# A change to a kernel

A Trainium2 kernel in raw Bass for eight cores. Each change is traced through the code before it is run; then its result is given, and at the end why.

## The inputs

From the reference program:

~~~python
kernel_name = 'mk_flamingo_gated_d1_seqx_r4_6cda47'
~~~

The reference program's inputs, by name, type and shape, before any split over the cores:

~~~text
x: float32 [16, 256, 512]
ctx_2048: float32 [16, 256, 512]
g_xattn: float32 [1]
g_ffn: float32 [1]
L0_xattn_time_decay: float32 [512]
L0_xattn_time_first: float32 [512]
L0_ffn_gate_w: float32 [8, 512]
L0_ffn_wd: float32 [8, 128, 512]
L0_ffn_bd: float32 [8, 128]
L0_ffn_wu: float32 [8, 512, 128]
L0_ffn_bu: float32 [8, 512]
L0_ffn_ws_d: float32 [128, 512]
L0_ffn_bs_d: float32 [128]
L0_ffn_ws_u: float32 [512, 128]
L0_ffn_bs_u: float32 [512]
~~~

## The kernel

This version passes the check below. Parts that the changes do not touch are left out, as marked.

~~~python
import numpy as np
import concourse.bass as bass
from concourse import mybir
from contextlib import ExitStack
B, T, C = 16, 256, 512
NE, BOT = 8, 128
P = 128
CORES = 8
ROWS = B * T // CORES
NT = ROWS // P
TILES_PER_SEQ = T // P
NC = C // P
NH = NE + 1
NG, PER_G = 3, 3
GROUP_H = PER_G * BOT
GROUP = [NE + GROUP_H, GROUP_H, GROUP_H]
GROUP_AT = [0, NC * GROUP[0], NC * (GROUP[0] + GROUP[1])]
WD_COLS = NC * sum(GROUP)
SLOT = P + 1
KB = 64
SPLIT_UP = 3
EPS = 1e-5
O_ID = 0
O_TD = O_ID + P
O_TF = O_TD + NC
O_GX = O_TF + NC
O_IOTA = O_GX + 2
N_SMALL = 160
AT_X = [0] + [C + N_SMALL + C + 2 * C * (t - 1) for t in range(1, NT)]
AT_SMALL = C
AT_CTX = [C + N_SMALL] + [AT_X[t] + C for t in range(1, NT)]
ROW = C + N_SMALL + C + 2 * C * (NT - 1)
def build(nc, rows, bias_up, bias_down, w_down, w_up, out):
    F32, F32R, U32 = mybir.dt.float32, mybir.dt.float32r, mybir.dt.uint32
    ACT = mybir.ActivationFunctionType
    ALU = mybir.AluOpType
    LN_EXP, GELU_TANH = "natural_log_exp_and_others", "gelu_and_others"
    out_d = out.rearrange("(t p) c -> t p c", p=P)
    stack = ExitStack()
    with stack:
        def sb(name, shape, dt=F32):
            return stack.enter_context(nc.sbuf_tensor(name, shape, dt))
        def ps(name, shape):
            return stack.enter_context(nc.psum_tensor(name, shape, F32))
        def sem(name):
            return stack.enter_context(nc.semaphore(name))
        wd_raw = sb("wd_raw", [P, WD_COLS])
        wu_raw = sb("wu_raw", [P, NH, C])
        wd_hi = sb("wd_hi", [P, WD_COLS], F32R)
        wd_lo = sb("wd_lo", [P, WD_COLS], F32R)
        wu_hi = sb("wu_hi", [P, NH, C], F32R)
        wu_lo = sb("wu_lo", [P, NH, C], F32R)
        bu_raw = sb("bu_raw", [KB, C])
        bu = sb("bu", [P, C], F32R)
        bd_raw = sb("bd_raw", [NH, BOT])
        bd_hi, bd_lo = sb("bd_hi", [NH, BOT], F32R), sb("bd_lo", [NH, BOT], F32R)
        bd = sb("bd", [P, sum(GROUP)], F32R)
        pm = sb("pm", [P, P], F32R)
        row = sb("row", [P, ROW])
        pk = sb("pk", [P, NT, C])
        identg = sb("identg", [P, P])
        nd = sb("nd", [P, 2, NC, 2, SLOT])
        decay_row = sb("decay_row", [P, NC, 2, SLOT])
        recip = sb("recip", [P, 2, NC, P])
        normed = sb("normed", [P, C])
        n_hi = sb("n_hi", [P, NC, P], F32R)
        n_lo = sb("n_lo", [P, NC, P], F32R)
        act_h = sb("act_h", [P, NG, PER_G, BOT])
        h_all = sb("h_all", [P, NH, P])
        h_hi = sb("h_hi", [P, NH, P], F32R)
        h_lo = sb("h_lo", [P, NH, P], F32R)
        combT = sb("combT", [P, P], F32R)
        rate, decay = sb("rate", [P, NC]), sb("decay", [P, NC])
        s_old, s_new = sb("s_old", [P, NC]), sb("s_new", [P, NC])
        e2g, tg = sb("e2g", [P, 2]), sb("tg", [P, 2])
        mhalf, minus1 = sb("mhalf", [P, 1]), sb("minus1", [P, 2])
        bn1, mv1 = sb("bn1", [P, NT, 6]), sb("mv1", [P, NT, 2])
        ve1, rs1, nm1 = sb("ve1", [P, NT]), sb("rs1", [P, NT]), sb("nm1", [P, NT])
        bn2, mv2 = sb("bn2", [P, NT + 1, 6]), sb("mv2", [P, NT, 2])
        ve2, rs2 = sb("ve2", [P, NT]), sb("rs2", [P, NT])
        lg, top = sb("lg", [P, NT, NE]), sb("top", [P, NT, 8])
        topi = sb("topi", [P, NT, 8], U32)
        gap, th = sb("gap", [P, NT]), sb("th", [P, NT])
        first, both = sb("first", [P, NT, NE]), sb("both", [P, NT, 2, NE])
        share = sb("share", [P, NT, NH])
        parts = sb("parts", [P, NT, 2, KB // 2], F32R)
        front_ps = ps("front_ps", [P, NC, 2, P])
        down_ps = ps("down_ps", [P, NG, C])
        hT_ps = ps("hT_ps", [P, 2, C])
        up_ps = ps("up_ps", [P, C])
# ... lines 91 to 93 left out
        def xs(t, a=0, b=C):
            return row[:, AT_X[t] + a:AT_X[t] + b]
        def cv(t, a=0, b=C):
            return row[:, AT_CTX[t] + a:AT_CTX[t] + b]
        def x1_half(h):
            return hT_ps[:, h, 0:C // 2]
        def normT_half(h):
            return down_ps[:, NG - 1 - h, 0:C // 2]
        def wd_at(w, g, c):
            at = GROUP_AT[g] + c * GROUP[g]
            return w[:, at:at + GROUP[g]]
        def wd_pair(w, g, half):
            at, n = GROUP_AT[g] + 2 * half * GROUP[g], 2 * GROUP[g]
            return w[:, at:at + n]
        def group_bias(g):
            at = sum(GROUP[:g])
            return bd[:, at:at + GROUP[g]]
        HALVES, WHOLE = [(0, 2), (2, NC)], [(0, NC)]
        PARTS = [HALVES] + [WHOLE] * (NT - 1)
        CUTS = [HALVES] * NT
        ENDS = [WHOLE] * (NT - 1) + [HALVES]
        def count_to(of, t, part=-1):
            before = sum(len(q) for q in of[:t])
            return before + (len(of[t]) if part < 0 else part + 1)
        def parts_to(t, part=-1):
            return count_to(PARTS, t, part)
        def cuts_to(t, part=-1):
            return count_to(CUTS, t, part)
        def ends_to(t, part=-1):
            return count_to(ENDS, t, part)
        ON_ACT = [1, 2, 2, None]
        def scaled_to(t, g):
            return sum(ON_ACT[u] != h for u in range(t + 1) for h in range(NG if u < t else g + 1))
        def low_to(t, g):
            return NG * (t - SPLIT_UP) + g + 1
        x0_in, small_in, bu_in, bd_in = sem("x0_in"), sem("small_in"), sem("bu_in"), sem("bd_in")
        rows_in = [sem(f"rows_in{t}") for t in range(1, NT)]
        wd_in = [sem(f"wd_in{g}") for g in range(NG)]
        wu_in = [sem(f"wu_in{g}") for g in range(NG)]
        out_done = [sem(f"out_done{t}") for t in range(NT)]
        wd_hi_done, wd_lo_done = [sem(f"wd_hi_done{g}") for g in range(NG)], sem("wd_lo_done")
        wd_lo_pool_done, wd_neg_done, wd_sum_done = sem("wd_lo_pool_done"), sem("wd_neg_done"), sem("wd_sum_done")
        wu_hi_done, wu_lo_done = sem("wu_hi_done"), sem("wu_lo_done")
        bu_zero, bu_hi_done, bu_done = sem("bu_zero"), sem("bu_hi_done"), sem("bu_done")
        bd_zero, bd_hi_done, bd_lo_done, bd_done = sem("bd_zero"), sem("bd_hi_done"), sem("bd_lo_done"), sem("bd_done")
        pm_done, comb_zero, parts_zero = sem("pm_done"), sem("comb_zero"), sem("parts_zero")
        u_split, e2g_done, tg_step, identg_done = sem("u_split"), sem("e2g_done"), sem("tg_step"), sem("identg_done")
        decay_step, scales_done = sem("decay_step"), sem("scales_done")
        decay_row_done = [sem(f"decay_row_done{half}") for half in range(2)]
        row_zero = sem("row_zero")
        mhalf_done, minus1_done, share0_done = sem("mhalf_done"), sem("minus1_done"), sem("share0_done")
        bn1_done, mv1_done, ve1_done = sem("bn1_done"), sem("mv1_done"), sem("ve1_done")
        rs1_done, nm1_done = sem("rs1_done"), sem("nm1_done")
        nm_step, nm1_pool_done = sem("nm_step"), sem("nm1_pool_done")
        p_done, pT_half = sem("p_done"), sem("pT_half")
        pv_done, pv_pool_done, pT_done = sem("pv_done"), sem("pv_pool_done"), sem("pT_done")
        sc_done, carry_done, scan_done, nd_done = sem("sc_done"), sem("carry_done"), sem("scan_done"), sem("nd_done")
        ln_done, r0_done, dr_done, r1_done = sem("ln_done"), sem("r0_done"), sem("dr_done"), sem("r1_done")
        y_done, yT_done, x1_done, x1_act_done = sem("y_done"), sem("yT_done"), sem("x1_done"), sem("x1_act_done")
        bn2_done, mv2_done, ve2_done = sem("bn2_done"), sem("mv2_done"), sem("ve2_done")
        rs2_done = sem("rs2_done")
        norm_done, normT_done = sem("norm_done"), sem("normT_done")
        n_hi_done, n_lo_done = sem("n_hi_done"), sem("n_lo_done")
        down_done, gate_step, th_done = sem("down_done"), sem("gate_step"), sem("th_done")
        parts_step, combT_sb = sem("parts_step"), sem("combT_sb")
        gelu_done, hT_done = sem("gelu_done"), sem("hT_done")
        scale_done, scale_act_done = sem("scale_done"), sem("scale_act_done")
        h_out_done, h_lo_done = sem("h_out_done"), sem("h_lo_done")
        up_done, fin_done = sem("up_done"), sem("fin_done")
        GS = 8
        block = stack.enter_context(nc.Block())
        @block.sync
        def _(sp):
            def load_rows(t):
                at = slice(AT_X[t], AT_X[t] + 2 * C)
                sp.dma_start(row[:, at], rows[:, at]).then_inc(rows_in[t - 1], 16)
            def load_down(g):
                at = slice(GROUP_AT[g], GROUP_AT[g] + NC * GROUP[g])
                sp.dma_start(wd_raw[:, at], w_down[:, at]).then_inc(wd_in[g], 16)
            def load_up(g):
                at = slice(PER_G * g, PER_G * (g + 1))
                sp.dma_start(wu_raw[:, at, :].rearrange("p n c -> p (n c)"),
                             w_up[:, PER_G * g * C:PER_G * (g + 1) * C]).then_inc(wu_in[g], 16)
            sp.dma_start(xs(0), rows[:, 0:C]).then_inc(x0_in, 16)
            at = slice(AT_SMALL, AT_CTX[0] + C)
            sp.dma_start(row[:, at], rows[:, at]).then_inc(small_in, 16)
            load_rows(1)
# ... lines 181 to 191 left out
            for t in range(NT):
                for part, (a, b) in enumerate(ENDS[t]):
                    at = slice(a * P, b * P)
                    sp.wait_ge(fin_done, ends_to(t, part))
                    sp.dma_start(out_d[t][:, at], xs(t, a * P, b * P)).then_inc(out_done[t], 16)
            for t in range(NT):
                sp.wait_ge(out_done[t], 16 * len(ENDS[t]))
        @block.tensor
        def _(pe):
            def keep_warm(n, w=ident):
                for _ in range(n):
                    nc.tensor.matmul(up_ps[:, 0:P], w, w, start=True, stop=True)
            def front_part(t, half, k):
                for c in (2 * half, 2 * half + 1):
                    src = pk[:, t, c * P:(c + 1) * P] if k == 1 else cv(t, c * P, (c + 1) * P)
                    last = nc.tensor.transpose(front_ps[:, c, k, :], src, ident)
                return last
            def transpose_first():
                for half in range(2):
                    pe.wait_ge(p_done, half + 1)
                    front_part(0, half, 1)
                    pe.wait_ge(pv_done, half + 1)
                    front_part(0, half, 0).then_inc(pT_done, 1)
            def transpose_front(t):
                if t == 1:
                    pe.wait_ge(pv_pool_done, 1)
                else:
                    pe.wait_ge(pv_done, t + 1)
                for half in range(2):
                    pe.wait_ge(nd_done, NC * (t - 1) + 2 * half + 2)
                    front_part(t, half, 1)
                    front_part(t, half, 0).then_inc(pT_done, 1)
            def place_x0():
                pe.wait_ge(x0_in, 16)
                for h in range(2):
                    nc.tensor.matmul(x1_half(h), ident, xs(0, h * C // 2, (h + 1) * C // 2), start=True, stop=False)
            def add_y0(h):
                pe.wait_ge(identg_done, 1)
                pe.wait_ge(y_done, h + 1)
                for i in range(2):
                    last = nc.tensor.matmul(hT_ps[:, h, i * P:(i + 1) * P], nd[:, 0, 2 * h + i, 0, 0:P], identg[:, :],
                                            start=False, stop=(i == 1))
                last.then_inc(yT_done, 1)
            def transpose_y(t):
                pe.wait_ge(gelu_done, NG * (t - 1) + 2)
                for part, (a, b) in enumerate(CUTS[t]):
                    pe.wait_ge(y_done, cuts_to(t, part))
                    for c in range(a, b):
                        last = nc.tensor.transpose(down_ps[:, 1, c * P:(c + 1) * P], nd[:, t % 2, c, 0, 0:P], ident)
                last.then_inc(yT_done, 1)
            def transpose_normed0(h):
                pe.wait_ge(norm_done, h + 1)
                for i in range(2):
                    c = 2 * h + i
                    last = nc.tensor.transpose(down_ps[:, NG - 1 - h, i * P:(i + 1) * P], normed[:, c * P:(c + 1) * P],
                                               ident)
                last.then_inc(normT_done, 1)
            def transpose_normed(t):
                pe.wait_ge(norm_done, parts_to(t))
                pe.wait_ge(gelu_done, NG * (t - 1) + 3)
                for c in range(NC):
                    last = nc.tensor.transpose(down_ps[:, 2, c * P:(c + 1) * P], normed[:, c * P:(c + 1) * P], ident)
                last.then_inc(normT_done, 1)
            def add_bias(g):
                nc.tensor.matmul(down_ps[:, g, 0:GROUP[g]], pm[:, :], group_bias(g), start=False, stop=True) \
                    .then_inc(down_done, 1)
            def down_high(t, g):
                acc = down_ps[:, g, 0:GROUP[g]]
                if t >= 1:
                    pe.wait_ge(gelu_done, NG * (t - 1) + g + 1)
                if g == 0 and t >= 1:
                    pe.wait_ge(gate_step, GS * (t - 1) + 1)
                if g == 1 and t >= 1:
                    pe.wait_ge(x1_done, t)
                if g == 2 or (g == 1 and t == 0):
                    pe.wait_ge(n_lo_done, parts_to(t))
                if t == 0:
                    pe.wait_ge(wd_hi_done[g], 2)
                for c in range(NC):
                    pe.wait_ge(n_hi_done, parts_to(t, c // 2 if len(PARTS[t]) > 1 else 0))
                    nc.tensor.matmul(acc, n_hi[:, c, :], wd_at(wd_hi, g, c), start=(c == 0), stop=False)
            def down_rest(t, g):
                acc = down_ps[:, g, 0:GROUP[g]]
                pe.wait_ge(n_lo_done, parts_to(t))
                for c in range(NC):
                    nc.tensor.matmul(acc, n_lo[:, c, :], wd_at(wd_hi, g, c), start=False, stop=False)
            def down_low(t, g):
                acc = down_ps[:, g, 0:GROUP[g]]
                for c in range(NC):
                    if g == NG - 1 and c == NC // 2:
                        transpose_h(t, 0)
                    if t == 0 and g == 0 and c == 0:
                        pe.wait_ge(wd_lo_pool_done, 1)
                    elif t == 0 and g < NG - 1:
                        pe.wait_ge(wd_lo_done, NC * g + c)
                    elif t == 0 and c == 0:
                        pe.wait_ge(wd_sum_done, 16)
                    nc.tensor.matmul(acc, n_hi[:, c, :], wd_at(wd_lo, g, c), start=False, stop=False)
                if t == 0 and g == 0:
                    pe.wait_ge(bd_done, 32)
                    pe.wait_ge(pm_done, 2)
                add_bias(g)
            def transpose_h(t, g):
                j = NG * t + g
                if ON_ACT[t] == g:
                    pe.wait_ge(scale_act_done, t + 1)
                else:
                    pe.wait_ge(scale_done, scaled_to(t, g))
                if j < 2:
                    pe.wait_ge(x1_act_done, j + 1)
                else:
                    pe.wait_ge(h_out_done, j - 1)
                    if (j - 2) // NG >= SPLIT_UP:
                        pe.wait_ge(h_lo_done, low_to((j - 2) // NG, (j - 2) % NG))
                for i in range(PER_G):
                    last = nc.tensor.transpose(hT_ps[:, j % 2, i * P:(i + 1) * P], act_h[:, g, i, :], ident)
                last.then_inc(hT_done, 1)
            def transpose_shares(t):
                pe.wait_ge(parts_step, 2 * t + 2)
                pe.wait_ge(h_out_done, NG * t + 1)
                if t >= SPLIT_UP:
                    pe.wait_ge(h_lo_done, low_to(t, 0))
                nc.tensor.transpose(hT_ps[0:KB, t % 2, GROUP_H:GROUP_H + P],
                                    parts[:, t, :, :].rearrange("p k e -> p (k e)").bitcast(F32),
                                    ident)
            def add_shares(t):
                pe.wait_ge(combT_sb, t + 1)
                if t == 0:
                    pe.wait_ge(bu_done, 1)
                nc.tensor.matmul(up_ps[:, :], combT[:, :], bu[:, :], start=False, stop=False)
            def up_plain(t, i):
                g = i // PER_G
                pe.wait_ge(h_out_done, NG * t + g + 1)
                if i == 0 and t >= 1:
                    pe.wait_ge(fin_done, t)
                if t == 0:
                    pe.wait_ge(wu_in[g], 16)
                if i == NH - 1:
                    add_shares(t)
                mm = nc.tensor.matmul(up_ps[:, :], h_all[:, i, :], wu_raw[:, i, :], start=(i == 0), stop=(i == NH - 1))
                if i % PER_G == PER_G - 1:
                    mm.then_inc(up_done, 1)
            def up(t, g):
# ... lines 335 to 341 left out
                for i in at:
                    nc.tensor.matmul(up_ps[:, :], h_hi[:, i, :], wu_hi[:, i, :], start=(i == 0), stop=False)
                pe.wait_ge(h_lo_done, low_to(t, g))
                for i in at:
                    nc.tensor.matmul(up_ps[:, :], h_lo[:, i, :], wu_hi[:, i, :], start=False, stop=False)
                if g == NG - 1:
                    add_shares(t)
                if t == SPLIT_UP:
                    pe.wait_ge(wu_lo_done, PER_G * (g + 1))
                for i in at:
                    last = nc.tensor.matmul(up_ps[:, :], h_hi[:, i, :], wu_lo[:, i, :], start=False,
                                            stop=(i == NH - 1))
                last.then_inc(up_done, 1)
            pe.wait_ge(parts_zero, 1)
            keep_warm(12, parts[:, 0:2, :, :].rearrange("p t k e -> p (t k e)").bitcast(F32))
            pe.wait_ge(small_in, 16)
            transpose_first()
            place_x0()
            keep_warm(20)
            transpose_front(1)
            add_y0(0)
            add_y0(1)
            keep_warm(7)
            transpose_normed0(0)
            transpose_normed0(1)
            down_high(0, 0)
            down_rest(0, 0)
            down_high(0, 1)
            down_low(0, 0)
            down_rest(0, 1)
            down_low(0, 1)
            down_high(0, 2)
            down_rest(0, 2)
            down_low(0, 2)
            transpose_h(0, 1)
            for t in range(NT):
                if t >= 1:
                    for g in range(NG):
                        down_high(t, g)
                        down_rest(t, g)
                        down_low(t, g)
                    transpose_h(t, 1)
                if t == 0:
                    for i in range(PER_G):
                        up_plain(t, i)
                    transpose_shares(t)
                    transpose_h(t, 2)
                    up_plain(t, 3)
                    up_plain(t, 4)
                    transpose_y(t + 1)
                    up_plain(t, 5)
# ... lines 393 to 396 left out
                    up_plain(t, 8)
                elif t < SPLIT_UP:
                    for i in range(PER_G + 1):
                        up_plain(t, i)
# ... lines 401 to 421 left out
        def _(act):
            def exp_k(t):
                if t == 0:
                    act.wait_ge(nm1_done, 1)
                else:
                    act.wait_ge(nm1_pool_done, t)
                for a, b in PARTS[t]:
                    nc.scalar.activation(pk[:, t, a * P:b * P], xs(t, a * P, b * P), ACT.Exp,
                                         bias=nm1[:, t:t + 1], scale=rs1[:, t:t + 1]).then_inc(p_done, 1)
            def decay_rows(half):
                at = slice(2 * half, 2 * half + 2)
                nc.scalar.activation(decay_row[:, at, :, 1:SLOT],
                                     decay[:, at].unsqueeze(2).unsqueeze(3).to_broadcast([P, 2, 2, P]),
                                     ACT.Copy).then_inc(decay_row_done[half], 1)
            def scan_copy(t, half):
                if t >= 2:
                    act.wait_ge(y_done, cuts_to(t - 2))
                    act.wait_ge(carry_done, t)
                act.wait_ge(pT_done, 2 * t + half + 1)
                for c in (2 * half, 2 * half + 1):
                    nc.scalar.activation(nd[:, t % 2, c, :, 1:SLOT], front_ps[:, c, :, :],
                                         ACT.Copy, scale=s_old[:, c:c + 1]).then_inc(sc_done, 1)
            def reciprocals(t, part):
                a, b = CUTS[t][part]
                act.wait_ge(nd_done, NC * t + b)
                if t >= 2:
                    act.wait_ge(y_done, cuts_to(t - 2))
                nc.scalar.activation(recip[:, t % 2, a:b, :], nd[:, t % 2, a:b, 1, 0:P], ACT.Ln).then_inc(ln_done, 1)
                act.wait_ge(ln_done, cuts_to(t, part))
                nc.scalar.activation(recip[:, t % 2, a:b, :], recip[:, t % 2, a:b, :], ACT.Exp,
                                     scale=-1.0).then_inc(r0_done, 1)
            def norm_hi(t):
                if t >= 1:
                    act.wait_ge(down_done, NG * t)
                for part, (a, b) in enumerate(PARTS[t]):
                    act.wait_ge(normT_done, parts_to(t, part))
                    src = normT_half(part) if t == 0 else down_ps[:, 2, :]
                    nc.scalar.activation(n_hi[:, a:b, :].rearrange("p c n -> p (c n)"), src,
                                         ACT.Copy).then_inc(n_hi_done, 1)
            def keep_x1():
                act.wait_ge(yT_done, 2)
                for h in range(2):
                    nc.scalar.activation(xs(0, h * C // 2, (h + 1) * C // 2), x1_half(h),
                                         ACT.Copy).then_inc(x1_act_done, 1)
            def gelu(t, g):
                j = NG * t + g
                act.wait_ge(down_done, j + 1)
                if t >= 1:
                    act.wait_ge(hT_done, j - NG + 1)
                if g == 0:
                    act.wait_ge(gate_step, GS * t + 1)
                at = GROUP[g] - GROUP_H
                nc.scalar.activation(act_h[:, g, :, :].rearrange("p i b -> p (i b)"), down_ps[:, g, at:at + GROUP_H],
                                     ACT.Gelu).then_inc(gelu_done, 1)
            def gate_tanh(t):
                act.wait_ge(gate_step, GS * t + 3)
                nc.scalar.activation(th[:, t:t + 1], gap[:, t:t + 1], ACT.Tanh, scale=-0.5).then_inc(th_done, 1)
            def h_out(t, g):
                j = NG * t + g
                act.wait_ge(hT_done, j + 1)
                to = h_all if t < SPLIT_UP else h_hi
                if t not in (0, SPLIT_UP):
                    act.wait_ge(up_done, j - NG + 1)
                nc.scalar.activation(to[:, PER_G * g:PER_G * (g + 1), :].rearrange("p i n -> p (i n)"),
                                     hT_ps[:, j % 2, 0:GROUP_H], ACT.Copy).then_inc(h_out_done, 1)
            def shares_copy(t):
                act.wait_ge(hT_done, NG * t + NG)
                if t >= 1:
                    act.wait_ge(up_done, NG * t)
                else:
                    act.wait_ge(comb_zero, 1)
                nc.scalar.activation(combT[0:KB, :], hT_ps[0:KB, t % 2, GROUP_H:GROUP_H + P],
                                     ACT.Copy).then_inc(combT_sb, 1)
            def down_high(g, half):
                act.wait_ge(wd_in[g], 16)
                nc.scalar.activation(wd_pair(wd_hi, g, half), wd_pair(wd_raw, g, half),
                                     ACT.Copy).then_inc(wd_hi_done[g], 1)
            def down_negate(g, half):
                act.wait_ge(wd_in[g], 16)
                nc.scalar.activation(wd_pair(wd_lo, g, half), wd_pair(wd_raw, g, half),
                                     ACT.Copy, scale=-1.0).then_inc(wd_neg_done, 1)
            def scale_h(t, g):
                j = NG * t + g
                act.wait_ge(gelu_done, j + 1)
                act.wait_ge(gate_step, GS * t + GS)
                for i in range(PER_G):
                    e = PER_G * g + i
                    last = nc.scalar.activation(act_h[:, g, i, :], act_h[:, g, i, :], ACT.Copy,
                                                scale=share[:, t, e:e + 1])
                last.then_inc(scale_act_done, 1)
            def up_high(i):
                act.wait_ge(wu_in[i // PER_G], 16)
                nc.scalar.activation(wu_hi[:, i, :], wu_raw[:, i, :], ACT.Copy).then_inc(wu_hi_done, 1)
            nc.scalar.preload_act_table_set(LN_EXP)
            act.wait_ge(small_in, 16)
# ... lines 517 to 520 left out
            exp_k(0)
            act.wait_ge(u_split, 2)
            nc.scalar.activation(s_old[:, :], s_old[:, :], ACT.Exp, scale=-1.0).then_inc(scales_done, 1)
            act.wait_ge(scales_done, 1)
            scan_copy(0, 0)
            nc.scalar.activation(s_new[:, :], s_new[:, :], ACT.Exp).then_inc(scales_done, 1)
            scan_copy(0, 1)
            decay_rows(1)
            exp_k(1)
            down_high(0, 0)
            reciprocals(0, 0)
            act.wait_ge(tg_step, 4)
            nc.scalar.activation(identg[:, :], ident, ACT.Copy, scale=tg[:, 0:1]).then_inc(identg_done, 1)
            act.wait_ge(bd_in, 16)
            nc.scalar.activation(bd_hi[:, :], bd_raw[:, :], ACT.Copy).then_inc(bd_hi_done, 1)
            reciprocals(0, 1)
            down_negate(2, 0)
            down_negate(2, 1)
            down_high(0, 1)
            down_high(2, 0)
            down_high(1, 0)
            norm_hi(0)
            down_high(1, 1)
            down_high(2, 1)
            keep_x1()
            nc.scalar.preload_act_table_set(GELU_TANH)
            scan_copy(1, 0)
            scan_copy(1, 1)
            gelu(0, 0)
            gate_tanh(0)
            act.wait_ge(bu_in, 16)
            act.wait_ge(bu_zero, 1)
            nc.scalar.activation(bu[0:KB, :], bu_raw[:, :], ACT.Copy).then_inc(bu_hi_done, 1)
            gelu(0, 1)
            scale_h(0, 1)
            h_out(0, 0)
            gelu(0, 2)
            nc.scalar.preload_act_table_set(LN_EXP)
            reciprocals(1, 0)
            h_out(0, 1)
            reciprocals(1, 1)
            exp_k(2)
            nc.scalar.preload_act_table_set(GELU_TANH)
            shares_copy(0)
            h_out(0, 2)
            scan_copy(2, 0)
            scan_copy(2, 1)
            norm_hi(1)
            up_high(0)
            up_high(1)
            gelu(1, 0)
            gate_tanh(1)
            up_high(2)
            gelu(1, 1)
            nc.scalar.preload_act_table_set(LN_EXP)
            h_out(1, 0)
            reciprocals(2, 0)
            reciprocals(2, 1)
            h_out(1, 1)
            exp_k(3)
            nc.scalar.preload_act_table_set(GELU_TANH)
            gelu(1, 2)
            scale_h(1, 2)
            shares_copy(1)
            h_out(1, 2)
            scan_copy(3, 0)
# ... lines 587 to 617 left out
        def _(dve):
            V = nc.vector
            def measure1(t):
                dve.wait_ge(x0_in if t == 0 else rows_in[t - 1], 16)
                V.bn_stats(bn1[:, t, :], xs(t)).then_inc(bn1_done, 1)
            def merge1(t):
                dve.wait_ge(bn1_done, t + 1)
                V.bn_aggr(mv1[:, t, :], bn1[:, t, :]).then_inc(mv1_done, 1)
                dve.wait_ge(mv1_done, t + 1)
                V.tensor_scalar(ve1[:, t:t + 1], mv1[:, t, 1:2], EPS, None, ALU.add).then_inc(ve1_done, 1)
            def shift1(t):
                dve.wait_ge(rs1_done, t + 1)
                V.scalar_tensor_tensor(nm1[:, t:t + 1], mv1[:, t, 0:1], -1.0, rs1[:, t:t + 1], ALU.mult,
                                       ALU.mult).then_inc(nm1_done, 1)
            def weigh_ctx(t):
                dve.wait_ge(small_in if t == 0 else rows_in[t - 1], 16)
                for part, (a, b) in enumerate(PARTS[t]):
                    dve.wait_ge(p_done, parts_to(t, part))
                    V.tensor_tensor(cv(t, a * P, b * P), cv(t, a * P, b * P), pk[:, t, a * P:b * P],
                                    ALU.mult).then_inc(pv_done, 1)
            def decay_rows(half):
                at = slice(2 * half, 2 * half + 2)
                dve.wait_ge(decay_step, 2)
                V.tensor_copy(decay_row[:, at, :, 1:SLOT],
                              decay[:, at].unsqueeze(2).unsqueeze(3).to_broadcast([P, 2, 2, P])) \
                    .then_inc(decay_row_done[half], 1)
            def carry(t):
                before = nd[:, t % 2, :, :, 0:1]
                if t >= 2:
                    dve.wait_ge(y_done, cuts_to(t - 2))
                if t % TILES_PER_SEQ == 0:
                    V.memset(before, 0.0).then_inc(carry_done, 1)
                else:
                    dve.wait_ge(scan_done, 2 * t)
                    V.tensor_copy(before, nd[:, (t - 1) % 2, :, :, P:SLOT]).then_inc(carry_done, 1)
            def scan(t, half):
                at = slice(2 * half, 2 * half + 2)
                dve.wait_ge(sc_done, NC * t + 2 * half + 2)
                dve.wait_ge(carry_done, t + 1)
                if t == 0:
                    dve.wait_ge(row_zero, 1)
                    dve.wait_ge(decay_row_done[half], 1)
                row = nd[:, t % 2, at, :, :].rearrange("p c k s -> p (c k s)")
                V.tensor_tensor_scan(row, decay_row[:, at, :, :].rearrange("p c k s -> p (c k s)"), row, 0.0,
                                     ALU.mult, ALU.add).then_inc(scan_done, 1)
            def present(t, half):
                dve.wait_ge(scan_done, 2 * t + half + 1)
                if t == 0:
                    dve.wait_ge(scales_done, 2)
                for c in (2 * half, 2 * half + 1):
                    V.scalar_tensor_tensor(nd[:, t % 2, c, :, 0:P], front_ps[:, c, :, :],
                                           s_new[:, c:c + 1], nd[:, t % 2, c, :, 0:P], ALU.mult,
                                           ALU.add).then_inc(nd_done, 1)
            def quotient(t, part):
                a, b = CUTS[t][part]
                r = recip[:, t % 2, a:b, :]
                num, den = nd[:, t % 2, a:b, 0, 0:P], nd[:, t % 2, a:b, 1, 0:P]
                dve.wait_ge(r0_done, cuts_to(t, part))
                V.tensor_tensor(den, den, r, ALU.mult).then_inc(dr_done, 1)
                dve.wait_ge(dr_done, cuts_to(t, part))
                V.scalar_tensor_tensor(r, den, 2.0, r, ALU.subtract, ALU.mult).then_inc(r1_done, 1)
                dve.wait_ge(r1_done, cuts_to(t, part))
                V.tensor_tensor(num, num, r, ALU.mult).then_inc(y_done, 1)
            def residual(t):
                dve.wait_ge(yT_done, parts_to(t))
                V.scalar_tensor_tensor(xs(t), down_ps[:, 1, :], tg[:, 0:1], xs(t), ALU.mult,
                                       ALU.add).then_inc(x1_done, 1)
            def stats2(t):
                if t == 0:
# ... lines 687 to 696 left out
                dve.wait_ge(mv2_done, t + 1)
                V.tensor_scalar(ve2[:, t:t + 1], mv2[:, t, 1:2], EPS, None, ALU.add).then_inc(ve2_done, 1)
            def norm(t):
                dve.wait_ge(rs2_done, t + 1)
                if t >= 1:
                    dve.wait_ge(normT_done, parts_to(t - 1))
                for part, (a, b) in enumerate(PARTS[t]):
                    src = x1_half(part) if t == 0 else xs(t)
                    V.tensor_scalar(normed[:, a * P:b * P], src, mv2[:, t, 0:1], rs2[:, t:t + 1], ALU.subtract,
                                    ALU.mult).then_inc(norm_done, 1)
            def norm_lo(t):
                if t >= 1:
                    dve.wait_ge(down_done, NG * t)
                for part, (a, b) in enumerate(PARTS[t]):
                    dve.wait_ge(n_hi_done, parts_to(t, part))
                    src = normT_half(part) if t == 0 else down_ps[:, 2, :]
                    V.tensor_tensor(n_lo[:, a:b, :].rearrange("p c n -> p (c n)"), src,
                                    n_hi[:, a:b, :].rearrange("p c n -> p (c n)").bitcast(F32),
                                    ALU.subtract).then_inc(n_lo_done, 1)
            def routing(t):
                base = GS * t
                dve.wait_ge(down_done, NG * t + 1)
                V.tensor_copy(lg[:, t, :], down_ps[:, 0, 0:NE]).then_inc(gate_step, 1)
                dve.wait_ge(gate_step, base + 1)
                V.max(top[:, t, :], lg[:, t, :]).then_inc(gate_step, 1)
                dve.wait_ge(gate_step, base + 2)
                V.tensor_tensor(gap[:, t:t + 1], top[:, t, 0:1], top[:, t, 1:2], ALU.subtract).then_inc(gate_step, 1)
                V.max_index(topi[:, t, :], top[:, t, :], lg[:, t, :]).then_inc(gate_step, 1)
                dve.wait_ge(gate_step, base + 4)
                V.tensor_scalar(first[:, t, :], iota, topi[:, t, 0:1], None, ALU.is_equal).then_inc(gate_step, 1)
                dve.wait_ge(gate_step, base + 5)
                V.scalar_tensor_tensor(both[:, t, 0, :], iota, topi[:, t, 1:2], first[:, t, :], ALU.is_equal,
                                       ALU.add).then_inc(gate_step, 1)
                V.scalar_tensor_tensor(both[:, t, 1, :], iota, topi[:, t, 1:2], first[:, t, :], ALU.is_equal,
                                       ALU.subtract).then_inc(gate_step, 1)
            def shares(t):
                dve.wait_ge(th_done, t + 1)
                dve.wait_ge(gate_step, GS * t + 7)
                V.scalar_tensor_tensor(share[:, t, 1:NH], both[:, t, 1, :], th[:, t:t + 1], both[:, t, 0, :], ALU.mult,
                                       ALU.add).then_inc(gate_step, 1)
            def down_low(g, c):
                dve.wait_ge(wd_hi_done[g], c // 2 + 1)
                V.tensor_tensor(wd_at(wd_lo, g, c), wd_at(wd_raw, g, c), wd_at(wd_hi, g, c).bitcast(F32),
                                ALU.subtract).then_inc(wd_lo_done, 1)
            def up_low(i):
                dve.wait_ge(wu_hi_done, i + 1)
                V.tensor_tensor(wu_lo[:, i, :], wu_raw[:, i, :], wu_hi[:, i, :].bitcast(F32),
                                ALU.subtract).then_inc(wu_lo_done, 1)
            def scale(t, g):
                j = NG * t + g
                dve.wait_ge(gelu_done, j + 1)
                if g == 0:
                    dve.wait_ge(gate_step, GS * t + GS)
                    if t == 0:
                        dve.wait_ge(share0_done, 1)
                V.tensor_tensor(act_h[:, g, :, :], act_h[:, g, :, :],
                                share[:, t, PER_G * g:PER_G * (g + 1)].unsqueeze(2).to_broadcast([P, PER_G, BOT]),
                                ALU.mult).then_inc(scale_done, 1)
            def h_low(t, g):
                j = NG * t + g
                at = slice(PER_G * g, PER_G * (g + 1))
                dve.wait_ge(h_out_done, j + 1)
                V.tensor_tensor(h_lo[:, at, :].rearrange("p i n -> p (i n)"), hT_ps[:, j % 2, 0:GROUP_H],
                                h_hi[:, at, :].rearrange("p i n -> p (i n)").bitcast(F32),
                                ALU.subtract).then_inc(h_lo_done, 1)
            def finish(t):
                dve.wait_ge(up_done, NG * t + NG)
                if t == 0:
                    dve.wait_ge(tg_step, 4)
                    dve.wait_ge(x1_act_done, 2)
                for a, b in ENDS[t]:
                    V.scalar_tensor_tensor(xs(t, a * P, b * P), up_ps[:, a * P:b * P], tg[:, 1:2],
                                           xs(t, a * P, b * P), ALU.mult, ALU.add).then_inc(fin_done, 1)
            V.memset(bd[:, :].bitcast(F32), 0.0).then_inc(bd_zero, 1)
            V.memset(combT[:, :].bitcast(F32), 0.0).then_inc(comb_zero, 1)
# ... lines 772 to 775 left out
            dve.wait_ge(small_in, 16)
            V.tensor_scalar(s_old[:, :], sm[:, O_TF:O_TF + NC], 0.0, None, ALU.max).then_inc(u_split, 1)
            V.tensor_scalar(s_new[:, :], sm[:, O_TF:O_TF + NC], 0.0, None, ALU.min).then_inc(u_split, 1)
            shift1(0)
            decay_rows(0)
            weigh_ctx(0)
            measure1(1)
            merge1(1)
            scan(0, 0)
            present(0, 0)
            scan(0, 1)
            present(0, 1)
            quotient(0, 0)
            quotient(0, 1)
            stats2(0)
            down_low(0, 1)
            norm(0)
            down_low(0, 2)
            norm_lo(0)
            down_low(0, 3)
            for c in range(NC):
                down_low(1, c)
            routing(0)
            shares(0)
            scale(0, 0)
            carry(1)
            scan(1, 0)
            measure1(2)
            merge1(2)
            present(1, 0)
            scan(1, 1)
            present(1, 1)
            scale(0, 2)
            quotient(1, 0)
            quotient(1, 1)
            weigh_ctx(2)
            residual(1)
            stats2(1)
            norm(1)
            carry(2)
            scan(2, 0)
            norm_lo(1)
# ... lines 818 to 868 left out
        def _(pool):
            Q = nc.gpsimd
            def rstd1(t):
                pool.wait_ge(ve1_done, t + 1)
                Q.tensor_tensor(rs1[:, t:t + 1], ve1[:, t:t + 1], mhalf[:, :], ALU.pow).then_inc(rs1_done, 1)
            def shift1(t):
                pool.wait_ge(rs1_done, t + 1)
                Q.tensor_tensor(nm1[:, t:t + 1], mv1[:, t, 0:1], rs1[:, t:t + 1], ALU.mult).then_inc(nm_step, 1)
                pool.wait_ge(nm_step, t)
                Q.tensor_tensor(nm1[:, t:t + 1], nm1[:, t:t + 1], minus1[:, 0:1], ALU.mult).then_inc(nm1_pool_done, 1)
            def gates():
                pool.wait_ge(e2g_done, 1)
                Q.tensor_tensor(tg[:, :], e2g[:, :], minus1[:, :], ALU.subtract).then_inc(tg_step, 1)
                pool.wait_ge(tg_step, 1)
                Q.tensor_tensor(tg[:, :], tg[:, :], minus1[:, :], ALU.pow).then_inc(tg_step, 1)
                pool.wait_ge(tg_step, 2)
                Q.tensor_scalar(tg[:, 0:1], tg[:, 0:1], 2.0, -1.0, ALU.mult, ALU.add).then_inc(tg_step, 1)
                Q.tensor_scalar(tg[:, 1:2], tg[:, 1:2], -1.0, 0.5, ALU.mult, ALU.add).then_inc(tg_step, 1)
            def rstd2(t):
                pool.wait_ge(ve2_done, t + 1)
                Q.tensor_tensor(rs2[:, t:t + 1], ve2[:, t:t + 1], mhalf[:, :], ALU.pow).then_inc(rs2_done, 1)
            def place_bias(k, half, ready):
                pool.wait_ge(ready, 1)
                Q.dma_start(bd[k:k + 1, NE:].rearrange("o (n b) -> o n b", b=BOT).bitcast(F32),
                            half[:, :].bitcast(F32)).then_inc(bd_done, 16)
            def share_parts(t):
                pool.wait_ge(gate_step, GS * t + GS)
                high = parts[:, t, :, 0:NH]
                Q.tensor_copy(high, share[:, t, :].unsqueeze(1).to_broadcast([P, 2, NH])).then_inc(parts_step, 1)
                pool.wait_ge(parts_step, 2 * t + 1)
                Q.tensor_tensor(parts[:, t, 0, NH:2 * NH], share[:, t, :], parts[:, t, 0, 0:NH].bitcast(F32),
                                ALU.subtract).then_inc(parts_step, 1)
            Q.memset(parts[:, :, :, :].bitcast(F32), 0.0).then_inc(parts_zero, 1)
            Q.memset(mhalf[:, :], -0.5).then_inc(mhalf_done, 1)
            Q.memset(decay_row[:, :, :, 0:1], 0.0).then_inc(row_zero, 1)
            Q.memset(pm[:, :].bitcast(F32), 0.0).then_inc(pm_done, 1)
            Q.memset(share[:, :, 0], 2.0).then_inc(share0_done, 1)
            pool.wait_ge(pm_done, 1)
            Q.memset(pm[0:2, :].bitcast(F32), 1.0).then_inc(pm_done, 1)
            Q.memset(minus1[:, :], -1.0).then_inc(minus1_done, 1)
            pool.wait_ge(mhalf_done, 1)
            pool.wait_ge(minus1_done, 1)
            rstd1(0)
            gates()
            rstd1(1)
            shift1(1)
            pool.wait_ge(bd_hi_done, 1)
            Q.tensor_tensor(bd_lo[:, :], bd_raw[:, :], bd_hi[:, :].bitcast(F32), ALU.subtract).then_inc(bd_lo_done, 1)
            pool.wait_ge(scan_done, 2)
            pool.wait_ge(rows_in[0], 16)
            pool.wait_ge(p_done, parts_to(1))
            pool.wait_ge(bd_lo_done, 1)
            Q.tensor_tensor(cv(1), cv(1), pk[:, 1, :], ALU.mult).then_inc(pv_pool_done, 1)
            pool.wait_ge(bd_zero, 1)
            place_bias(0, bd_hi, bd_hi_done)
            place_bias(1, bd_lo, bd_lo_done)
            pool.wait_ge(wd_neg_done, 2)
            at = slice(GROUP_AT[NG - 1], GROUP_AT[NG - 1] + NC * GROUP[NG - 1])
            Q.dma_start(wd_lo[:, at], wd_raw[:, at], accum_op=ALU.add).then_inc(wd_sum_done, 16)
            rstd2(0)
            pool.wait_ge(wd_hi_done[0], 1)
            pool.wait_ge(pv_pool_done, 1)
            Q.tensor_tensor(wd_at(wd_lo, 0, 0), wd_at(wd_raw, 0, 0), wd_at(wd_hi, 0, 0).bitcast(F32),
                            ALU.subtract).then_inc(wd_lo_pool_done, 1)
            pool.wait_ge(parts_zero, 1)
            pool.wait_ge(share0_done, 1)
            share_parts(0)
            rstd1(2)
            shift1(2)
            pool.wait_ge(wd_lo_pool_done, 1)
            pool.wait_ge(bu_hi_done, 1)
            pool.wait_ge(parts_step, 2)
            pool.wait_ge(pv_done, 3)
            Q.tensor_tensor(bu[KB // 2:KB, :], bu_raw[KB // 2:KB, :], bu[KB // 2:KB, :].bitcast(F32),
                            ALU.subtract).then_inc(bu_done, 1)
            pool.wait_ge(bu_done, 1)
            rstd2(1)
            rstd1(3)
            shift1(3)
            share_parts(1)
            rstd2(2)
            share_parts(2)
            rstd2(3)
            share_parts(3)
def kernel(x, ctx_2048, g_xattn, g_ffn, L0_xattn_time_decay, L0_xattn_time_first, L0_ffn_gate_w, L0_ffn_wd,
# ... lines 954 to 956 left out
    def a(v):
        return np.asarray(v)
    rows = np.concatenate([a(L0_ffn_gate_w), a(L0_ffn_ws_d), a(L0_ffn_wd).reshape(NE * BOT, C)])
    cols = rows.reshape(-1, NC, P).transpose(2, 1, 0)
    at = np.cumsum([0] + GROUP)
    w_down = np.concatenate([cols[:, :, at[g]:at[g + 1]].reshape(P, -1) for g in range(NG)], axis=1)
    wu_all = np.concatenate([a(L0_ffn_ws_u)[None], a(L0_ffn_wu)])
# ... lines 964 to 975 left out
    def rows_of(k):
        x_k, ctx_k = (a(v).reshape(CORES, NT, P, C)[k] for v in (x, ctx_2048))
        pieces = [x_k[0], smalls, ctx_k[0]]
        for t in range(1, NT):
            pieces += [x_k[t], ctx_k[t]]
        return np.ascontiguousarray(np.concatenate(pieces, axis=1))
    nc = bacc.Bacc("TRN2", target_bir_lowering=False, num_devices=CORES)
    shared = {"bias_up": bias_up, "bias_down": bias_down, "w_down": w_down, "w_up": w_up}
    per_core = [{"rows": rows_of(k), **shared} for k in range(CORES)]
    aps = [nc.dram_tensor(name, v.shape, mybir.dt.from_np(v.dtype), kind="ExternalInput").ap()
           for name, v in per_core[0].items()]
    out = nc.dram_tensor("out", (ROWS, C), mybir.dt.float32, kind="ExternalOutput").ap()
# ... lines 988 to 991 left out
~~~

## The check

Each version is built for the chip and then run in the instruction-level simulator with its race detector on. The run must end, and the outputs must be finite and agree with the reference within bounds. A version can fail by a data race, a semaphore race, a deadlock, NaN or inf, wrong values, a read of memory that it has not written, or a refusal by the build. The simulator fills memory that was never written with NaN and refuses most reads of bytes that still belong to an earlier tile.

## Change 1, to the kernel above

~~~diff
--- before.py
+++ after.py
@@ -63,6 +63,7 @@
         decay_row = sb("decay_row", [P, NC, 2, SLOT])
         recip = sb("recip", [P, 2, NC, P])
         normed = sb("normed", [P, C])
+        n_raw = sb("n_raw", [P, NC, P])
         n_hi = sb("n_hi", [P, NC, P], F32R)
         n_lo = sb("n_lo", [P, NC, P], F32R)
         act_h = sb("act_h", [P, NG, PER_G, BOT])
@@ -132,7 +133,8 @@
         wu_in = [sem(f"wu_in{g}") for g in range(NG)]
         out_done = [sem(f"out_done{t}") for t in range(NT)]
         wd_hi_done, wd_lo_done = [sem(f"wd_hi_done{g}") for g in range(NG)], sem("wd_lo_done")
-        wd_lo_pool_done, wd_neg_done, wd_sum_done = sem("wd_lo_pool_done"), sem("wd_neg_done"), sem("wd_sum_done")
+        wd_lo_pool_done, wd_neg_done = sem("wd_lo_pool_done"), sem("wd_neg_done")
+        wd_sum_done = [sem(f"wd_sum_done{g}") for g in range(NG)]
         wu_hi_done, wu_lo_done = sem("wu_hi_done"), sem("wu_lo_done")
         bu_zero, bu_hi_done, bu_done = sem("bu_zero"), sem("bu_hi_done"), sem("bu_done")
         bd_zero, bd_hi_done, bd_lo_done, bd_done = sem("bd_zero"), sem("bd_hi_done"), sem("bd_lo_done"), sem("bd_done")
@@ -153,7 +155,7 @@
         bn2_done, mv2_done, ve2_done = sem("bn2_done"), sem("mv2_done"), sem("ve2_done")
         rs2_done = sem("rs2_done")
         norm_done, normT_done = sem("norm_done"), sem("normT_done")
-        n_hi_done, n_lo_done = sem("n_hi_done"), sem("n_lo_done")
+        n_hi_done, n_lo_done, n_raw_done = sem("n_hi_done"), sem("n_lo_done"), sem("n_raw_done")
         down_done, gate_step, th_done = sem("down_done"), sem("gate_step"), sem("th_done")
         parts_step, combT_sb = sem("parts_step"), sem("combT_sb")
         gelu_done, hT_done = sem("gelu_done"), sem("hT_done")
@@ -265,7 +267,7 @@
                     pe.wait_ge(x1_done, t)
                 if g == 2 or (g == 1 and t == 0):
                     pe.wait_ge(n_lo_done, parts_to(t))
-                if t == 0:
+                if (t, g) in ((0, 0), (0, 2), (1, 1)):
                     pe.wait_ge(wd_hi_done[g], 2)
                 for c in range(NC):
                     pe.wait_ge(n_hi_done, parts_to(t, c // 2 if len(PARTS[t]) > 1 else 0))
@@ -282,14 +284,22 @@
                         transpose_h(t, 0)
                     if t == 0 and g == 0 and c == 0:
                         pe.wait_ge(wd_lo_pool_done, 1)
-                    elif t == 0 and g < NG - 1:
-                        pe.wait_ge(wd_lo_done, NC * g + c)
-                    elif t == 0 and c == 0:
-                        pe.wait_ge(wd_sum_done, 16)
+                    elif t == 0 and g == 0:
+                        pe.wait_ge(wd_lo_done, c)
+                    elif (t, g) in ((0, 2), (1, 1)) and c == 0:
+                        pe.wait_ge(wd_sum_done[g], 16)
                     nc.tensor.matmul(acc, n_hi[:, c, :], wd_at(wd_lo, g, c), start=False, stop=False)
                 if t == 0 and g == 0:
                     pe.wait_ge(bd_done, 32)
                     pe.wait_ge(pm_done, 2)
+                add_bias(g)
+            def down_plain(g):
+                acc = down_ps[:, g, 0:GROUP[g]]
+                pe.wait_ge(wd_in[g], 16)
+                pe.wait_ge(n_lo_done, 2)
+                pe.wait_ge(n_raw_done, 2)
+                for c in range(NC):
+                    nc.tensor.matmul(acc, n_raw[:, c, :], wd_at(wd_raw, g, c), start=(c == 0), stop=False)
                 add_bias(g)
             def transpose_h(t, g):
                 j = NG * t + g
@@ -366,10 +376,8 @@
             transpose_normed0(1)
             down_high(0, 0)
             down_rest(0, 0)
-            down_high(0, 1)
             down_low(0, 0)
-            down_rest(0, 1)
-            down_low(0, 1)
+            down_plain(1)
             down_high(0, 2)
             down_rest(0, 2)
             down_low(0, 2)
@@ -458,6 +466,11 @@
                     src = normT_half(part) if t == 0 else down_ps[:, 2, :]
                     nc.scalar.activation(n_hi[:, a:b, :].rearrange("p c n -> p (c n)"), src,
                                          ACT.Copy).then_inc(n_hi_done, 1)
+            def keep_n():
+                act.wait_ge(n_lo_done, 2)
+                for h in range(2):
+                    nc.scalar.activation(n_raw[:, 2 * h:2 * h + 2, :].rearrange("p c n -> p (c n)"), normT_half(h),
+                                         ACT.Copy).then_inc(n_raw_done, 1)
             def keep_x1():
                 act.wait_ge(yT_done, 2)
                 for h in range(2):
@@ -538,11 +551,12 @@
             down_negate(2, 1)
             down_high(0, 1)
             down_high(2, 0)
-            down_high(1, 0)
+            down_negate(1, 0)
             norm_hi(0)
-            down_high(1, 1)
             down_high(2, 1)
+            keep_n()
             keep_x1()
+            down_negate(1, 1)
             nc.scalar.preload_act_table_set(GELU_TANH)
             scan_copy(1, 0)
             scan_copy(1, 1)
@@ -563,6 +577,8 @@
             nc.scalar.preload_act_table_set(GELU_TANH)
             shares_copy(0)
             h_out(0, 2)
+            down_high(1, 0)
+            down_high(1, 1)
             scan_copy(2, 0)
             scan_copy(2, 1)
             norm_hi(1)
@@ -793,8 +809,6 @@
             down_low(0, 2)
             norm_lo(0)
             down_low(0, 3)
-            for c in range(NC):
-                down_low(1, c)
             routing(0)
             shares(0)
             scale(0, 0)
@@ -891,6 +905,10 @@
                 pool.wait_ge(ready, 1)
                 Q.dma_start(bd[k:k + 1, NE:].rearrange("o (n b) -> o n b", b=BOT).bitcast(F32),
                             half[:, :].bitcast(F32)).then_inc(bd_done, 16)
+            def add_raw(g, negated):
+                pool.wait_ge(wd_neg_done, negated)
+                at = slice(GROUP_AT[g], GROUP_AT[g] + NC * GROUP[g])
+                Q.dma_start(wd_lo[:, at], wd_raw[:, at], accum_op=ALU.add).then_inc(wd_sum_done[g], 16)
             def share_parts(t):
                 pool.wait_ge(gate_step, GS * t + GS)
                 high = parts[:, t, :, 0:NH]
@@ -922,14 +940,13 @@
             pool.wait_ge(bd_zero, 1)
             place_bias(0, bd_hi, bd_hi_done)
             place_bias(1, bd_lo, bd_lo_done)
-            pool.wait_ge(wd_neg_done, 2)
-            at = slice(GROUP_AT[NG - 1], GROUP_AT[NG - 1] + NC * GROUP[NG - 1])
-            Q.dma_start(wd_lo[:, at], wd_raw[:, at], accum_op=ALU.add).then_inc(wd_sum_done, 16)
+            add_raw(2, 2)
             rstd2(0)
             pool.wait_ge(wd_hi_done[0], 1)
             pool.wait_ge(pv_pool_done, 1)
             Q.tensor_tensor(wd_at(wd_lo, 0, 0), wd_at(wd_raw, 0, 0), wd_at(wd_hi, 0, 0).bitcast(F32),
                             ALU.subtract).then_inc(wd_lo_pool_done, 1)
+            add_raw(1, 4)
             pool.wait_ge(parts_zero, 1)
             pool.wait_ge(share0_done, 1)
             share_parts(0)
~~~

### Trace

1. Hunks in order.
- New SBUF tensor `n_raw` [P, NC, P] fp32, 2048 B per partition.
- `wd_sum_done` becomes a list of three; `n_raw_done` is new.
- PE `down_high` waits on `wd_hi_done[g]` only for (0,0), (0,2), (1,1).
- PE `down_low` waits on `wd_lo_done` only for (0,0), and on `wd_sum_done[g]` for (0,2) and (1,1).
- New `down_plain(g)`: fp32 matmuls of `n_raw` by `wd_raw` into `down_ps` bank g. It replaces `down_high(0, 1)`, `down_rest(0, 1)` and `down_low(0, 1)`.
- ACT: new `keep_n` copies `normT_half` to `n_raw`. Group 1's early `down_high` calls become `down_negate(1, ...)`; `down_high(1, 0/1)` move after `h_out(0, 2)`.
- DVE: the four `down_low(1, c)` go.
- Pool: `add_raw(g, negated)`, called as (2,2) and (1,4).

2. Space and semaphores. The large tensors come to 3×18560 for the down weights, 3×18432 for the up weights, 17024 for `row`, 8192 for `pk`, 8256 for `nd`, 13824 for the `h` tensors and smaller ones, about 191 to 192 thousand bytes in all. With 2048 more this is near 194 thousand, against about 212992 usable, and the margin is far above 5 KiB. The semaphore count grows by three, to roughly one hundred, against the 256 on the core, of which some are reserved. Both close.

3. Who writes `n_raw` before PE reads it? `keep_n` writes c = 0,1 with h=0 and c = 2,3 with h=1, each incrementing `n_raw_done`. `down_plain` has `pe.wait_ge(n_raw_done, 2)`, so all four chunks are written. Sources are `normT_half(0)` in bank 2 and `normT_half(1)` in bank 1, columns 0:256. The copy has matching sizes and the destination is full fp32.

4. Bank conflicts around `keep_n`. Could ACT read bank 1 or 2 while DVE's `norm_lo(0)` reads it? The Trainium skill's PSUM page counts two engines reading one bank and quadrant as a collision. `act.wait_ge(n_lo_done, 2)` requires both DVE reads finished. Could PE overwrite bank 1 first? `down_plain(1)` waits for `n_raw_done` 2 before its start matmul. Bank 2 is next written by `down_high(0, 2)`, behind that wait on the same queue. Between them PE writes only bank 0, in `down_high(0, 0)`, `down_rest(0, 0)` and `down_low(0, 0)`. No overlap remains.

5. Accumulation in `down_plain(1)`. Chunk 0 has `start=True`, chunks 1 to 3 add, and `add_bias(1)` ends the group and increments `down_done`. The output is 384 fp32, inside a bank. No other group is open in bank 1. Operands are both fp32, while `add_bias` has F32R operands; PSUM adds fp32 either way, and `up_plain` with `add_shares` makes the same mixture in one bank. The bias needs `bd_done` 32 and `pm_done` 2, waited on at the end of `down_low(0, 0)`, earlier on PE. `wd_raw` group 1 is covered by `pe.wait_ge(wd_in[g], 16)`. `down_done` still goes 1, 2, 3 for groups 0, 1, 2, as `gelu` expects.

6. Counts on `wd_lo_done`. DVE now increments it for (0,1), (0,2), (0,3). PE waits for 1, 2, 3 at c = 1, 2, 3, after `wd_lo_pool_done` at c=0. The former threshold NC*1+c for group 1 is gone along with its producers. No printed wait asks for more.

7. Group 1's split for t=1. High: ACT `down_high(1, 0)` and `(1, 1)` bring `wd_hi_done[1]` to 2, and PE `down_high(1, 1)` waits for exactly 2. `down_rest(1, 1)` follows on the queue. Low: `down_negate(1, half)` writes minus the rounded weights into `wd_lo`, then the accumulating DMA adds `wd_raw`, giving raw minus high, the same form already used for group 2. `down_low(1, 1)` waits for `wd_sum_done[1]` 16 at c=0. Every t ≥ 2 use follows on PE.

8. Is `wd_neg_done` ambiguous with two groups? All increments come from ACT in queue order: (2,0), (2,1), (1,0), (1,1) give 1 to 4. The 2 waited for by `add_raw(2, 2)` means group 2 complete, and 4 means group 1 complete. The DMA skill page warns that one semaphore for two DMAs in flight is unsafe and that accumulates on the same bytes lose writes. Here each DMA has its own semaphore, regions are disjoint ([GROUP_AT[1], +1536) and [GROUP_AT[2], +1536)), and the negated writes finished first. A DMA accumulate must come from GpSimd, and `Q.dma_start` is that. ACT's wait on `wd_in[1]` precedes the negation, so the load of the source is also ordered.

9. Deadlock through Pool? `add_raw(1, 4)` blocks Pool until ACT's `down_negate(1, 1)`, behind `norm_hi(0)`, `keep_n` and `keep_x1`. `keep_n` needs DVE `norm_lo(0)`, which needs `norm(0)` and thus `rstd2(0)`; that call stands before `add_raw(1, 4)` on Pool. DVE `down_low(0, 2)` and `(0, 3)` need ACT `down_high(0, 1)`, before `norm_hi(0)`. `keep_x1` needs `yT_done` 2 from `add_y0`, which precedes the normalisation. `bd_done` and `wd_lo_pool_done` do not depend on the new wait. No cycle appears.

10. Deadlock through PE and ACT? `down_plain` waits for `keep_n`, which stands before `gelu(0, 0)`; `keep_n` needs nothing from any down group. `scan_copy(1, ...)` needs transposes issued before them. PE's `down_low(0, 2)` calls `transpose_h(0, 0)`, needing `scale_done` 1 and `x1_act_done` 1; the DVE path is `routing(0)`, `shares(0)`, `scale(0, 0)`, with `gelu(0, 0)` and `gate_tanh(0)` fed by `down_done` 1. It runs. The later `down_high(1, ...)` on ACT wait only for `wd_in[1]`.

11. Waits lost with removed blocks. PE's `down_high(0, 1)` carried `n_lo_done`; `down_rest(0, 0)` and `down_plain` both wait for it. DVE's removed block ordered it after ACT's group 1 high copies; does a later DVE write need that? `residual(1)` reads bank 1 after `yT_done` 3, and `transpose_y(1)` waited for `gelu_done` 2, after `keep_n` on ACT. `xs(1)`'s earlier ACT read precedes the `scan_copy` increments DVE waits for. `norm_hi(1)` and `norm_lo(1)` rewrite the split only after `down_done` 3. Nothing depended on the lost wait.

12. Left out, among other lines: the SP load order of the weights, part of `stats2` and the tail of `kernel`; nothing printed there turns on this diff.

13. Weighing: no fault was found. The riskiest new access is PE's start matmul into bank 1 over the half that ACT still copies, closed by `pe.wait_ge(n_raw_done, 2)`. The next is the accumulate into group 1 of `wd_lo`, closed by `pool.wait_ge(wd_neg_done, negated)` and `wd_sum_done[1]`. The forecast is a pass.

Verdict before the run: it passes the check (chance of passing: 92 in 100).

### Result

The version passed the check. It also gave the right result on a Trainium2 chip.

## Why change 1 passed

A near version failed with a data race:

~~~text
PsumBankConflict: PSUM bank conflict (core 0): Activation READ(down_ps) and the earlier DVE READ(down_ps) both use PSUM bank 4, partitions 0-31, and nothing orders them: the earlier instruction is DVE instruction #37 and engine Activation is only synchronized with DVE instructions through #35.
Prior Instruction I-986 : DVE TensorTensor wait:S[n_hi_done]>=1 out=[dt.float32r@n_lo_set:[[512, 128], [1, 256]]] in=[dt.float32@down_ps_set+1024:[[1536, 128], [1, 256]], dt.float32@n_hi_set:[[512, 128], [1, 256]]] op=AluOpType.subtract  update:S[n_lo_done]++1
[cut]
~~~

From that version to this one:

~~~diff
--- before.py
+++ after.py
@@ -468,4 +468,5 @@
                                          ACT.Copy).then_inc(n_hi_done, 1)
             def keep_n():
+                act.wait_ge(n_lo_done, 2)
                 for h in range(2):
                     nc.scalar.activation(n_raw[:, 2 * h:2 * h + 2, :].rearrange("p c n -> p (c n)"), normT_half(h),
@@ -553,6 +554,6 @@
             down_negate(1, 0)
             norm_hi(0)
+            down_high(2, 1)
             keep_n()
-            down_high(2, 1)
             keep_x1()
             down_negate(1, 1)
~~~

The easiest place to break is `keep_n`, a second ScalarE read of banks that VectorE's `norm_lo(0)` also reads. Both depend on `norm_hi(0)`: `norm_lo` waits only for `n_hi_done`, and ACT runs straight on, so `norm_hi(0)` orders neither reader behind the other. The line `act.wait_ge(n_lo_done, 2)` does: `norm_lo(0)` increments `n_lo_done` once per half, so 2 means both DVE reads have finished.

The near version lacks that line. Its message names an ACT READ of `down_ps` against DVE TensorTensor I-986, which waits for `n_hi_done` 1 and reads `down_ps_set+1024`, that is index 2 or `normT_half(0)`, in bank 4. ACT knew DVE only through #35, and I-986 is #37. The ACT instruction is cut from the message, but it can only be `keep_n`'s first copy: `norm_hi(0)`'s copy of that half precedes I-986 through `n_hi_done`, and ACT's later reads of that bank wait for `down_done`, which PE raises only after its own wait for `n_lo_done` 2. The near diff also moves `down_high(2, 1)` ahead of `keep_n()`, but that call waits only for `wd_in[2]`, so the move orders nothing with DVE.

The rule comes from the message and from the Trainium skill's PSUM page: two engines on one bank and quadrant collide, reads against reads included. Before the change ACT's only copies from those halves were those of `norm_hi(0)`, and `norm_lo` waited for each half's copy.

On the other side, `pe.wait_ge(n_raw_done, 2)` holds group 1's start matmul until the copies are done.

The trace in hindsight. Step 4 decided it: it asked whether ACT reads bank 1 or 2 while `norm_lo(0)` does, and closed it with `act.wait_ge(n_lo_done, 2)`; the near version's failure without that line supports this. Its indices 1 and 2 are within `down_ps`; the message's bank 4 is index 2. Step 13 ranked PE's start matmul first, while the near run broke on the two reads that step 4 had closed. The pass settles for the simulator the deadlock doubts of steps 9 and 10 and the lost waits of step 11; the chip run is reported separately as right. Step 12 leaves the unprinted lines open without resting on them.

To carry over. When a change adds another engine's read of a PSUM bank, check that waits order it before or after each other engine's reads of that bank and quadrant, not only after the writer, and that the next writer waits for the new read.
